# A change to a kernel

A Trainium2 kernel in raw Bass. Each change is traced through the code before it is run; then its result is given, and at the end why.

## The inputs

From the reference program:

~~~python
kernel_name = 'mk_conv_seq_d1_conv_nhwc512_08b3f2'
_drawn_inputs = setup_inputs
def setup_inputs(seed: int = 0):
    np.random.seed(seed)
    _w = jnp.asarray
    def _rec_inputs():
        import jax
        import jax.numpy as jnp
        _gk = jax.random.key(seed)
        x = 7.22e-05 + 1 * jax.random.normal(jax.random.fold_in(_gk, 1), (16, 32, 32, 512), jnp.float32)
        return x
    x = _rec_inputs()
    def _L0_conv_setup():
        import jax, jax.numpy as jnp
        import numpy as np
        CH = 512
        HEADS = 8
        HEAD_CH = 64
        HIDDEN = HEADS * HEAD_CH
        GROUPS = 32
        EPS = 1e-05
        def group_norm(x, scale, offset):
            b, h, w, c = x.shape
            xg = x.reshape(b, h, w, GROUPS, c // GROUPS)
            mean = jnp.mean(xg, axis=(1, 2, 4), keepdims=True)
            var = jnp.var(xg, axis=(1, 2, 4), keepdims=True)
            xg = (xg - mean) * jax.lax.rsqrt(var + EPS)
            return xg.reshape(b, h, w, c) * scale + offset
        key = jax.random.key(seed)
        ks = jax.random.split(key, 6)
        x = jax.random.normal(ks[0], (16, 32, 32, CH), dtype=jnp.float32)
        gn_scale = jnp.ones((CH,), dtype=jnp.float32)
        gn_offset = jnp.zeros((CH,), dtype=jnp.float32)
        w_qkv = jax.random.normal(ks[1], (CH, 3 * HIDDEN), dtype=jnp.float32) * 0.02
        w_out = jax.random.normal(ks[2], (HIDDEN, CH), dtype=jnp.float32) * 0.02
        b_out = jax.random.normal(ks[3], (CH,), dtype=jnp.float32) * 0.02
        return {'x': x, 'gn_scale': gn_scale, 'gn_offset': gn_offset, 'w_qkv': w_qkv, 'w_out': w_out, 'b_out': b_out}
    _L0_conv_all = _L0_conv_setup()
    _L0_conv_in = {k: v for k, v in _L0_conv_all.items() if k in ('gn_scale', 'gn_offset', 'w_qkv', 'w_out', 'b_out', )}
    del _L0_conv_all
    return {
        "x": x,
        "L0_conv_gn_scale": _L0_conv_in["gn_scale"],
        "L0_conv_gn_offset": _L0_conv_in["gn_offset"],
        "L0_conv_w_qkv": _L0_conv_in["w_qkv"],
        "L0_conv_w_out": _L0_conv_in["w_out"],
        "L0_conv_b_out": _L0_conv_in["b_out"],
    }
def setup_inputs(seed=0):
    import zlib
    import numpy as np
    out = dict(_drawn_inputs(seed))
    spreads = {'L0_conv_gn_scale': (1.0, 0.6), 'L0_conv_gn_offset': (0.0, 0.742)}
    factors = {'L0_conv_b_out': 3.014}
    for name, (base, spread) in spreads.items():
        noise = np.random.default_rng([zlib.crc32(name.encode()), seed]).standard_normal(out[name].shape)
        drawn = base * np.exp(spread * noise) if base else spread * noise
        out[name] = jnp.asarray(drawn.astype(out[name].dtype))
    for name, factor in factors.items():
        out[name] = (out[name] * factor).astype(out[name].dtype)
    return out
~~~

## The kernel

This version passes the check below. Parts that the changes do not touch are left out, as marked.

~~~python
import numpy as np
import concourse.bass as bass
from concourse import mybir
from contextlib import ExitStack
F32, F16, I32 = mybir.dt.float32, mybir.dt.float16, mybir.dt.int32
ACT = mybir.ActivationFunctionType
ALU = mybir.AluOpType
AX = mybir.AxisListType
P = 128
B, TOK, CH = 16, 1024, 512
HEADS, HD = 8, 64
GROUP = 16
EPS = 1e-5
CC = CH // P
TB = TOK // P
HALF = 512
VW = 130
LO = HD + 1
PV_COLS = 3 * (LO + HD) + LO
UNITS = 64
TOP = 2.0 ** 14
ROWC = 2.0 ** 15
PLACED = 6 * 16
SHIFT_UP = 8 * float(np.log(2.0))
EXPONENT = 0x7F800000
RSQRT_GUESS = float(0x5F3759DF)
NEWTON = 3
PIECES = 2 * CC
NORMED_MAX = float(GROUP * TOK) ** 0.5
Q_SCALE, K_SCALE, V_SCALE = 3, 4, 5
DVE_STEPS = 7
TOPS_PER_W = [3, 2, 3, 2, 3, 2, 2, 1]
def head_slot(pair, hh):
    return (pair % 2) * 2 + hh
def rows_of(hh):
    return slice(hh * HD, hh * HD + HD)
def v_slot(head):
    return head + 4 if head < 4 else head - 4
def head_tops(pair, hh):
    maxima = [("max", pair, hh, qb, kh) for qb in range(TB) for kh in range(2)]
    return maxima[:10] + [("shift", pair, hh, 0)] + maxima[10:] + [("shift", pair, hh, 1)]
def top_uses(step, u, last=False):
    w, hh = u % 8, u // 8
    if last and step == 3 and hh == 1:
        return []
    done = sum(TOPS_PER_W[:w])
    return head_tops(*((step, 1) if hh == 0 else ((step + 1) % 4, 0)))[done:done + TOPS_PER_W[w]]
TOPS_SINCE_SHIFT = (7, sum(TOPS_PER_W[:4]))
SIDE = [
    {0: "qk", 1: ("ot", 2, 0), 2: "qk", 3: ("ot", 2, 1), 4: "qk", 5: "qk", 6: ("ot", 3, 0),
     7: ("ot", 3, 1), 8: "out", 10: "out", 12: "out", 13: "out", 14: "out", 15: "out"},
    {0: "qk", 1: "xt", 2: "qk", 3: "xt", 4: "qk", 5: "xt", 6: "qk", 7: "xt", 8: "xt", 9: "xt", 10: "xt",
     11: "xt", 13: "out", 14: "out"},
    {0: ("ot", 0, 0), 1: ("ot", 0, 1), 2: "mean", 3: "qk", 4: "var", 5: "qk", 6: "qk", 7: "qk", 12: "v",
     13: "v", 14: "v"},
    {0: "qk", 1: ("ot", 1, 0), 2: "qk", 3: ("ot", 1, 1), 4: "qk", 5: "qk", 8: "v", 10: "v", 12: "v",
     13: "v", 14: "v"},
]
TOPS_AHEAD = [[1, 0], [0, 0]]
TOP_PLACES = [[(1, 2, 3), (2, 2, 3)], [(0, 1, 3), (1, 1, 3)]]
PLACE_AT = 10
SPLIT = ("qk", "v", "out")
def side_uses(step, u, first=False, last=False):
    kind = SIDE[step].get(u)
    if kind is None:
        return []
    if kind[0] == "ot":
        return [] if first and step == 0 else [kind]
    n = sum(k == kind for at, k in SIDE[step].items() if at < u)
    if kind == "qk":
        return [] if last and step == 3 else [("qk", (step + 1) % 4, "qk"[n % 2], n // 2)]
    if kind == "out":
        return [] if first else [("out", n + (list(SIDE[0].values()).count("out") if step == 1 else 0))]
    if last:
        return []
    if kind == "v":
        n += list(SIDE[2].values()).count("v") if step == 3 else 0
    return [(kind, n)]
def side_before(step, u, first=False, last=False):
    if u > 0:
        return side_uses(step, u - 1, first, last)
    return side_uses(step - 1, 15, first, last) if step > 0 else []
def follows_split(step, u, first=False, last=False):
    return any(use[0] in SPLIT for use in side_before(step, u, first, last))
def image_of(use, b, step):
    if use[0] in ("xt", "mean", "var", "v") or (use[0] == "qk" and step == 3):
        return b + 1
    if use[0] == "out" or (use[0] == "ot" and step == 0):
        return b - 1
    return b
def image_before(use, b, step, u):
    return image_of(use, b, step if u > 0 else step - 1)
SIDE_PROLOGUE = ([("xt", t) for t in range(TB)] + [("mean", 0), ("var", 0)]
                 + [("qk", 0, "qk"[i % 2], i // 2) for i in range(4)] + [("v", t) for t in range(TB)])
PROLOGUE = (SIDE_PROLOGUE[:-TB]
            + [use for t in range(TB) for use in [("v", t)] + head_tops(0, 0)[9 * t // 4:9 * (t + 1) // 4]])
EPILOGUE = [("ot", pair, half) for pair in (2, 3) for half in (0, 1)] + [("out", t) for t in range(TB)]
IMAGE_USES = [x for s in range(4) for u in range(16) for x in side_uses(s, u)]
HI_PARTS = ("qk", "v", "ot")
class Count:
    PER_IMAGE = {"side": len(IMAGE_USES), "hi": sum(x[0] in HI_PARTS for x in IMAGE_USES),
                 "top": HEADS * 18, "shifts": 2 * HEADS}
    def __init__(self, side=0, hi=0, top=0, shifts=0, mark=None):
        self.side, self.hi, self.top, self.shifts, self.top_bank = side, hi, top, shifts, 0
        self.mark = dict(mark or {"qk": 0, "v": 0, "ot": 0})
    def passed(self, use):
        if use[0] in ("max", "shift"):
            self.top = self.top + 1
            self.top_bank = 1 - self.top_bank
            if use[0] == "shift":
                self.shifts = self.shifts + 1
            return
        self.side = self.side + 1
        self.hi = self.hi + (use[0] in HI_PARTS)
        if use[0] in self.mark:
            self.mark[use[0]] = self.side
    def later(self, images):
        n = {name: images * per for name, per in self.PER_IMAGE.items()}
        then = Count(self.side + n["side"], self.hi + n["hi"], self.top + n["top"], self.shifts + n["shifts"],
                     {kind: at + n["side"] for kind, at in self.mark.items()})
        then.top_bank = self.top_bank
        return then
def wait(eng, sem, count):
    if not isinstance(count, int) or count > 0:
        eng.wait_ge(sem, count)
def conv_attention(nc, x, gamma, beta, w_qkv, w_out, b_out, out):
    x_blocks = x.rearrange("b h w c -> (b h w) c").rearrange("(n p) c -> n p c", p=P)
    out_blocks = out.rearrange("b h w c -> (b h w) c").rearrange("(n p) c -> n p c", p=P)
    ctx = ExitStack()
    with ctx:
        def sb(name, shape, dt):
            return ctx.enter_context(nc.sbuf_tensor(name, shape, dt))
        def ps(name, shape, dt):
            return ctx.enter_context(nc.psum_tensor(name, shape, dt))
        def sem(name):
            return ctx.enter_context(nc.semaphore(name))
        ident32 = sb("ident32", [P, P], F32)
        ident16 = sb("ident16", [P, P], F16)
        group_mean = sb("group_mean", [P, P], F32)
        gam = sb("gam", [P, CC], F32)
        bet = sb("bet", [P, CC], F32)
        bias = sb("bias", [P, CH], F32)
# ... lines 143 to 155 left out
        work = sb("work", [P, 6 * TOK], F32)
# ... lines 157 to 173 left out
        V = sb("V", [P, TB, 12, VW], F16)
        mx = sb("mx", [P, 2, TB, 2], F32)
        mx8 = sb("mx8", [P, TB], F32)
        ms = sb("ms", [P, 2, TB], F16)
        P32 = sb("P32", [P, 2, 2 * HALF], F32)
        Ph = sb("Ph", [P, 4, 2 * HALF], F16)
        Pl = sb("Pl", [P, 4, 2 * HALF], F16)
        pv_sum = sb("pv_sum", [P, 2, 4, LO + HD], F32)
        den = sb("den", [P, 2, 4], F32)
        O32 = sb("O32", [P, 2, TB, P], F32)
        OT = sb("OT", [P, 2, CC, TOK], F16)
        res = sb("res", [P, 4, CH], F32)
# ... lines 186 to 190 left out
        ST = ps("ST", [P, 2, 2 * HALF], F32)
        PV = ps("PV", [P, 512], F32)
        SD = ps("SD", [P, 512], F32)
        TP = ps("TP", [P, 2, 512], F32)
# ... lines 195 to 208 left out
        side_filled = sem("side_filled")
# ... lines 210 to 224 left out
        xn_lo = sem("xn_lo")
        v_moved = sem("v_moved")
        mx8_ready = sem("mx8_ready")
        shift_ready = sem("shift_ready")
        scores_ready = sem("scores_ready")
        exp_done = sem("exp_done")
        lo_dve = sem("lo_dve")
        lo_pool = sem("lo_pool")
        pv_done = sem("pv_done")
        pv_out = sem("pv_out")
        den_ready = sem("den_ready")
        o_normed = sem("o_normed")
        def wait_placed(eng, pairs):
            for hh in range(2):
                wait(eng, placed[hh], PLACED * pairs)
        block = ctx.enter_context(nc.Block())
        @block.sync
        def _(sp):
            sp.dma_start(w_stage, w_qkv.rearrange("(c p) n -> p c n", p=P)).then_inc(w_loaded, 16)
            sp.dma_start(wo_stage, w_out.rearrange("(c p) n -> p c n", p=P)).then_inc(w_loaded, 16)
            sp.dma_start(gam[:], gamma.rearrange("(c p) -> p c", p=P), allow_slow_non_contiguous=True).then_inc(w_loaded, 16)
            sp.dma_start(bet[:], beta.rearrange("(c p) -> p c", p=P), allow_slow_non_contiguous=True).then_inc(w_loaded, 16)
            sp.dma_start(bias[:], b_out.rearrange("(o c) -> o c", o=1).to_broadcast([P, CH])
                         ).then_inc(w_loaded, 16)
            def load_x(image, t, filled):
                src = x_blocks[bass.ds(sp.snap(image * TB + t), 1)].rearrange("o p c -> p (o c)")
                wait(sp, side_filled, filled)
                sp.dma_start(x_in[:, t % 2, :], src).then_inc(x_loaded[t % 2], 16)
            def load_res(image, t):
                src = x_blocks[bass.ds(sp.snap(image * TB + t), 1)].rearrange("o p c -> p (o c)")
                wait(sp, stored[t % 4], 32 * image + 16 * (t // 4))
                sp.dma_start(res[:, t % 4, :], src).then_inc(res_loaded[t % 4], 16)
            def store(image, t, drained):
                dst = out_blocks[bass.ds(sp.snap(image * TB + t), 1)].rearrange("o p c -> p (o c)")
                wait(sp, side_drained, drained)
                sp.dma_start(dst, res[:, t % 4, :]).then_inc(stored[t % 4], 16)
            def place(pair, cnt):
                sp.wait_ge(side_drained, cnt.mark["qk"])
                for hh in range(2):
                    r, other, slot = rows_of(hh), rows_of(1 - hh), head_slot(pair, hh)
                    q_hi, k_hi = QK_hi[r, pair % 2, 0, :], QK_hi[r, pair % 2, 1, :]
                    for dst, src in ((Q1[r, slot, :], q_hi), (K1[r, slot, :], k_hi),
                                     (Q1[other, slot, :], q_hi), (K1[other, slot, :], QK_lo[r, 1, :]),
                                     (Q2[r, slot, :], QK_lo[r, 0, :]), (K2[r, slot, :], k_hi)):
                        sp.dma_start(dst, src).then_inc(placed[hh], 16)
            def step(b, s, cnt, first=False, last=False):
                filled = []
                if s == 2:
                    for t in range(4):
                        load_res(b, t)
                for u in range(16):
                    for use in side_uses(s, u, first, last):
                        cnt.passed(use)
                        if use[0] == "xt":
                            filled.append(cnt.side)
                            if use[1] < TB - 2:
                                load_x(b + 1, use[1] + 2, filled[use[1]])
                        if use[0] == "out":
                            store(b - 1, use[1], cnt.side)
                            if use[1] < 4:
                                load_res(b - 1, use[1] + 4)
                    if s == 0 and u == 9 and not last:
                        load_x(b + 1, 0, cnt.side)
                        load_x(b + 1, 1, cnt.side)
                    if u == PLACE_AT and not (last and s == 3):
                        place((s + 1) % 4, cnt)
            cnt = Count()
            for use in SIDE_PROLOGUE:
                cnt.passed(use)
                if use[0] == "xt":
                    load_x(0, use[1], use[1] - 1)
                if use == ("qk", 0, "k", 1):
                    place(0, cnt)
            step(0, 0, cnt, first=True)
            step(0, 1, cnt, first=True)
            with nc.Fori(0, B - 2, engines=[sp.engine], hint_back_edge=True) as b:
                now = cnt.later(b)
                step(b, 2, now)
                step(b, 3, now)
                step(b + 1, 0, now)
                step(b + 1, 1, now)
            now = cnt.later(B - 2)
            step(B - 2, 2, now)
            step(B - 2, 3, now)
            for s in range(4):
                step(B - 1, s, now, last=True)
            for use in EPILOGUE:
                now.passed(use)
                if use[0] == "out":
                    store(B - 1, use[1], now.side)
                    if use[1] < 4:
                        load_res(B - 1, use[1] + 4)
            for t in range(4):
                sp.wait_ge(stored[t], 32 * B)
        @block.gpsimd
        def _(pool):
            nc.gpsimd.memset(ident32[:], 0.0).then_inc(const_ready, 1)
            nc.gpsimd.memset(group_mean[:], 1.0 / GROUP).then_inc(const_ready, 1)
            pool.wait_ge(const_ready, 2)
            nc.gpsimd.affine_select(out=ident32[:], in_=ident32[:], compare_op=ALU.not_equal, fill=1.0, base=0,
                                    pattern=[[-1, P]], channel_multiplier=1).then_inc(const_ready, 1)
            grouped = group_mean[:].rearrange("p (g c) -> p g c", c=GROUP)
            nc.gpsimd.affine_select(out=grouped, in_=grouped, compare_op=ALU.is_ge, fill=0.0, base=0,
                                    pattern=[[-GROUP, P // GROUP], [0, GROUP]], channel_multiplier=1
                                    ).then_inc(const_ready, 1)
            pool.wait_ge(const_ready, 4)
            nc.gpsimd.affine_select(out=grouped, in_=grouped, compare_op=ALU.is_ge, fill=0.0, base=GROUP - 1,
# ... lines 332 to 334 left out
            nc.gpsimd.partition_all_reduce(top[:, 0:3], red[:, 0:3], P, bass.bass_isa.ReduceOp.max
                                           ).then_inc(maxima_out, 1)
            pool.wait_ge(setup_done, 1)
            def newton(image):
                n = 4 * NEWTON * image
                pool.wait_ge(guess_ready, image + 1)
                for i in range(0, 4 * NEWTON, 4):
                    nc.gpsimd.tensor_tensor(nt[:, 0, :], root, root, ALU.mult).then_inc(newton_step, 1)
                    pool.wait_ge(newton_step, n + i + 1)
                    nc.gpsimd.tensor_tensor(nt[:, 1, :], nt[:, 0, :], half_v, ALU.mult).then_inc(newton_step, 1)
                    pool.wait_ge(newton_step, n + i + 2)
                    nc.gpsimd.tensor_tensor(nt[:, 0, :], three_halves, nt[:, 1, :], ALU.subtract
                                            ).then_inc(newton_step, 1)
                    pool.wait_ge(newton_step, n + i + 3)
                    nc.gpsimd.tensor_tensor(root, root, nt[:, 0, :], ALU.mult).then_inc(newton_step, 1)
                    pool.wait_ge(newton_step, n + i + 4)
            def low_xn(image, i):
                c, tokens = i % CC, bass.ts(i // CC, HALF)
                pool.wait_ge(xn_hi, PIECES * image + i + 1)
                nc.gpsimd.tensor_tensor(xn[:, 1, c, tokens], xT[:, c, tokens], xn[:, 0, c, tokens],
                                        ALU.subtract).then_inc(xn_lo, 1)
            def add_bias(image, t):
                pool.wait_ge(res_loaded[t % 4], 32 * image + 16 * (t // 4) + 16)
                nc.gpsimd.tensor_tensor(res[:, t % 4, :], res[:, t % 4, :], bias[:], ALU.add
                                        ).then_inc(res_biased, 1)
            def low_probs(b, v):
                pool.wait_ge(exp_done, UNITS * b + v + 1)
                wait(pool, pv_done, UNITS * b + v - 3)
                nc.gpsimd.tensor_tensor(Pl[:, v % 4, :], P32[:, v % 2, :], Ph[:, v % 4, :], ALU.subtract
                                        ).then_inc(lo_pool, 1)
            def normalise(b, half):
                pool.wait_ge(den_ready, 16 * b + half + 1)
                pair, hh, q = half // 4 % 4, half // 2 % 2, half % 2
                nc.gpsimd.tensor_tensor(O32[:, pair % 2, 4 * q:4 * q + 4, rows_of(hh)],
                                        pv_sum[:, half % 2, :, 0:HD],
                                        den[:, half % 2, :].unsqueeze(2).to_broadcast([P, 4, HD]), ALU.mult
                                        ).then_inc(o_normed, 1)
            LATE_BIAS = {(0, 12): 4, (0, 14): 5, (0, 15): 6, (1, 2): 7}
            def step(b, s, first=False, last=False):
                for u in range(16):
                    v = 16 * s + u
                    if v % 2 == 0 and not (first and v == 0):
                        low_probs(b, v - 1)
                    if v % 4 == 1 and not (first and v == 1):
                        normalise(b, v // 4 - 1)
                    if s == 2 and u == 5 and not last:
                        newton(b + 1)
                    if s == 2 and 8 <= u and not last:
                        low_xn(b + 1, u - 8)
                    if s == 3 and u < 4:
                        add_bias(b, u)
                    if (s, u) in LATE_BIAS and not first:
                        add_bias(b - 1, LATE_BIAS[s, u])
            newton(0)
            for i in range(PIECES):
                low_xn(0, i)
            step(0, 0, first=True)
            step(0, 1, first=True)
            with nc.Fori(0, B - 2, engines=[pool.engine], hint_back_edge=True) as b:
                step(b, 2)
                step(b, 3)
                step(b + 1, 0)
                step(b + 1, 1)
            step(B - 2, 2)
            step(B - 2, 3)
            for s in range(4):
                step(B - 1, s, last=True)
            low_probs(B - 1, UNITS - 1)
            normalise(B - 1, 15)
            for t in range(4, 8):
                add_bias(B - 1, t)
        @block.scalar
        def _(act):
            def side(use, image, cnt):
                if use[0] in HI_PARTS or use[0] == "xt":
                    act.wait_ge(side_filled, cnt.side + 1)
                if use[0] == "qk":
                    _, pair, which, half = use
                    wait_placed(act, 4 * image + pair - 1)
                    i, col = (0, Q_SCALE) if which == "q" else (1, K_SCALE)
                    nc.scalar.activation(QK_hi[:, pair % 2, i, bass.ts(half, HALF)], SD[:], ACT.Identity,
                                         scale=sc[:, col:col + 1]).then_inc(side_hi, 1)
                if use[0] == "v":
                    wait(act, v_moved, image)
                    nc.scalar.activation(V[:, use[1], 4:12, 0:HD],
                                         SD[:].rearrange("p (h d) -> p h d", d=HD), ACT.Identity,
                                         scale=sc[:, V_SCALE:V_SCALE + 1]).then_inc(side_hi, 1)
                if use[0] == "xt":
                    wait(act, xn_lo, PIECES * image)
                    wait(act, xn_hi, PIECES * image)
                    nc.scalar.activation(xT[:, :, bass.ts(use[1], P)], SD[:].rearrange("p (c n) -> p c n", c=CC),
                                         ACT.Copy).then_inc(side_drained, 1)
                if use[0] == "ot":
                    _, pair, half = use
                    nc.scalar.activation(OT[:, 0, pair, bass.ts(half, HALF)], SD[:], ACT.Copy
                                         ).then_inc(side_hi, 1)
                cnt.passed(use)
            def silu_parts(image, i):
                c, tokens = i % CC, bass.ts(i // CC, HALF)
                act.wait_ge(coef_ready, image + 1)
                wait(act, xn_f32, PIECES * image + i - 1)
                nc.scalar.activation(z[:, i % 2], xT[:, c, tokens], ACT.Identity, scale=az[:, c:c + 1],
                                     bias=bz[:, c:c + 1])
                nc.scalar.activation(th[:, i % 2], xT[:, c, tokens], ACT.Tanh, scale=ah[:, c:c + 1],
                                     bias=bh[:, c:c + 1]).then_inc(silu_ready, 1)
            def exponentials(b, v):
                act.wait_ge(scores_ready, UNITS * b + v + 1)
                if v % 2 == 0:
                    wait(act, lo_dve, 32 * b + v // 2)
                else:
                    wait(act, lo_pool, 32 * b + v // 2)
                nc.scalar.activation(P32[:, v % 2, :], ST[:, v % 2, :], ACT.Exp, scale=cns[:, 0:1])
                wait(act, pv_done, UNITS * b + v - 3)
                nc.scalar.activation(Ph[:, v % 4, :], ST[:, v % 2, :], ACT.Exp, scale=cns[:, 0:1]
                                     ).then_inc(exp_done, 1)
            def sums_out(b, half):
                act.wait_ge(pv_done, UNITS * b + 4 * half + 4)
                wait(act, o_normed, 16 * b + half - 1)
                nc.scalar.activation(pv_sum[:, half % 2].rearrange("p q c -> p (q c)")[:, 0:PV_COLS],
                                     PV[:, 0:PV_COLS], ACT.Copy).then_inc(pv_out, 1)
            def step(b, s, cnt, first=False, last=False):
                for u in range(16):
                    v = 16 * s + u
                    for use in side_before(s, u, first, last):
                        side(use, image_before(use, b, s, u), cnt)
                    exponentials(b, v)
                    if v % 4 == 1 and not (first and v == 1):
                        sums_out(b, v // 4 - 1)
                    if s == 2 and 7 <= u < 15 and not last:
                        silu_parts(b + 1, u - 7)
            cnt = Count()
            for use in PROLOGUE[:TB]:
                side(use, 0, cnt)
            act.wait_ge(wq_ready, 1)
            nc.scalar.activation(w_abs, wq[:, 0], ACT.Abs).then_inc(w_abs_ready, 1)
            act.wait_ge(setup_done, 1)
            for use in SIDE_PROLOGUE[TB:]:
                side(use, 0, cnt)
                if use[0] == "var":
                    for i in range(PIECES):
                        silu_parts(0, i)
# ... lines 476 to 488 left out
            sums_out(B - 1, 15)
            for use in EPILOGUE:
                side(use, B - 1, now)
        @block.vector
        def _(dve):
            steps = [0]
            def then(ins):
                steps[0] += 1
                ins.then_inc(setup_step, 1)
                dve.wait_ge(setup_step, steps[0])
            def scale_of(dst, inverse, size):
                n = size.shape[1]
                then(nc.vector.tensor_scalar(size, size, 1e-30, None, ALU.max))
                then(nc.vector.tensor_scalar(pw[:, 0:n].bitcast(I32), size.bitcast(I32), EXPONENT, None,
                                             ALU.bitwise_and))
                then(nc.vector.tensor_scalar(inverse, pw[:, 0:n], 1.0 / TOP, None, ALU.mult))
                then(nc.vector.reciprocal(dst, inverse))
            def side(use, image, cnt):
                kind = use[0]
                if kind == "xt":
                    cnt.passed(use)
                    return
                dve.wait_ge(side_filled, cnt.side + 1)
                if kind in HI_PARTS:
                    dve.wait_ge(side_hi, cnt.hi + 1)
                if kind == "qk":
                    _, pair, which, half = use
                    cols = bass.ts(half, HALF)
                    wait_placed(dve, 4 * image + pair)
                    i, col = (0, Q_SCALE) if which == "q" else (1, K_SCALE)
                    nc.vector.scalar_tensor_tensor(out=QK_lo[:, i, cols], in0=SD[:], scalar=sc[:, col:col + 1],
                                                   in1=QK_hi[:, pair % 2, i, cols], op0=ALU.mult,
                                                   op1=ALU.subtract).then_inc(side_drained, 1)
                if kind == "v":
                    wait(dve, v_moved, image)
                    nc.vector.scalar_tensor_tensor(
                        out=V[:, use[1], 4:12, LO:LO + HD], in0=SD[:].rearrange("p (h d) -> p h d", d=HD),
                        scalar=sc[:, V_SCALE:V_SCALE + 1], in1=V[:, use[1], 4:12, 0:HD],
                        op0=ALU.mult, op1=ALU.subtract).then_inc(side_drained, 1)
                if kind == "ot":
                    _, pair, half = use
                    cols = bass.ts(half, HALF)
                    nc.vector.tensor_tensor(OT[:, 1, pair, cols], SD[:], OT[:, 0, pair, cols],
                                            ALU.subtract).then_inc(side_drained, 1)
                if kind == "out":
                    dve.wait_ge(res_biased, TB * image + use[1] + 1)
                    nc.vector.scalar_tensor_tensor(out=res[:, use[1] % 4, :], in0=SD[:],
                                                   scalar=cns[:, 1:2], in1=res[:, use[1] % 4, :],
                                                   op0=ALU.mult, op1=ALU.add).then_inc(side_drained, 1)
                if kind == "mean":
                    n = DVE_STEPS * image
                    nc.vector.tensor_copy(gmean, SD[:, 0:CC]).then_inc(side_drained, 1)
# ... lines 541 to 545 left out
                    nc.vector.tensor_tensor(vd, dev2, mv[:, :, 1], ALU.add).then_inc(dev_ready, 1)
                if kind == "var":
                    n = DVE_STEPS * image + 2
                    nc.vector.tensor_scalar(veps, SD[:, 0:CC], EPS, None, ALU.add
# ... lines 550 to 558 left out
            def shifts(hh, half, cnt):
                blocks = slice(4 * half, 4 * half + 4)
                dve.wait_ge(top_drained, cnt.top)
                nc.vector.tensor_reduce(mx8[:, blocks], mx[:, hh, blocks], AX.X, ALU.max).then_inc(mx8_ready, 1)
                dve.wait_ge(mx8_ready, cnt.shifts + 1)
                nc.vector.tensor_scalar(ms[:, hh, blocks], mx8[:, blocks], cns[:, 3:4], -1.0 / (HD * ROWC),
                                        ALU.subtract, ALU.mult).then_inc(shift_ready, 1)
            def top_use(use, cnt):
                dve.wait_ge(top_filled, cnt.top + 1)
                if use[0] == "max":
                    _, pair, hh, qb, kh = use
                    nc.vector.reduce_max(mx[:, hh, qb, kh:kh + 1], TP[:, cnt.top_bank], AX.X
                                         ).then_inc(top_drained, 1)
                else:
                    _, pair, hh, half = use
                    r = rows_of(1 - hh)
                    nc.vector.tensor_copy(Q2[r, head_slot(pair, hh), bass.ts(half, HALF)], TP[r, cnt.top_bank]
                                          ).then_inc(top_drained, 1)
                cnt.passed(use)
                if use[0] == "max" and use[3:] in ((3, 1), (7, 1)):
                    shifts(use[2], use[3] // 4, cnt)
            def channel_stats(image, i, cnt):
                dve.wait_ge(side_drained, cnt.side)
                c, half = i // 2, i % 2
                stats = nc.vector.bn_stats(st[:, c, 6 * half:6 * half + 6], xT[:, c, bass.ts(half, HALF)])
                if i == 7:
                    stats.then_inc(bn_done, 1)
            def aggregate(image):
                for c in range(CC):
                    aggr = nc.vector.bn_aggr(mv[:, c, :], st[:, c, :])
                aggr.then_inc(chan_stats, 1)
                dve.wait_ge(chan_stats, image + 1)
            def coefficients(image):
                n = DVE_STEPS * image + 3
                dve.wait_ge(newton_step, 4 * NEWTON * (image + 1))
                nc.vector.tensor_tensor(a_c, gam[:], root, ALU.mult).then_inc(dve_step, 1)
                dve.wait_ge(dve_step, n + 1)
                nc.vector.tensor_tensor(ma_c, gmean, a_c, ALU.mult).then_inc(dve_step, 1)
                dve.wait_ge(dve_step, n + 2)
                nc.vector.tensor_tensor(b_c, bet[:], ma_c, ALU.subtract).then_inc(dve_step, 1)
                dve.wait_ge(dve_step, n + 3)
                nc.vector.tensor_scalar(ah, a_c, 0.5, None, ALU.mult)
                nc.vector.tensor_scalar(bh, b_c, 0.5, None, ALU.mult).then_inc(dve_step, 1)
                dve.wait_ge(dve_step, n + 4)
                nc.vector.tensor_scalar(az, ah, sc[:, 2:3], None, ALU.mult)
                nc.vector.tensor_scalar(bz, bh, sc[:, 2:3], None, ALU.mult).then_inc(coef_ready, 1)
            def silu(image, i):
                c, tokens = i % CC, bass.ts(i // CC, HALF)
                dve.wait_ge(silu_ready, PIECES * image + i + 1)
                nc.vector.scalar_tensor_tensor(out=xT[:, c, tokens], in0=th[:, i % 2], scalar=1.0, in1=z[:, i % 2],
                                               op0=ALU.add, op1=ALU.mult).then_inc(xn_f32, 1)
                dve.wait_ge(xn_f32, PIECES * image + i + 1)
                nc.vector.tensor_copy(xn[:, 0, c, tokens], xT[:, c, tokens]).then_inc(xn_hi, 1)
            def low_probs(b, v):
                dve.wait_ge(exp_done, UNITS * b + v + 1)
                wait(dve, pv_done, UNITS * b + v - 3)
                nc.vector.tensor_tensor(Pl[:, v % 4, :], P32[:, v % 2, :], Ph[:, v % 4, :], ALU.subtract
                                        ).then_inc(lo_dve, 1)
            def sums(b, half):
                dve.wait_ge(pv_out, 16 * b + half + 1)
                nc.vector.reciprocal(den[:, half % 2, :], pv_sum[:, half % 2, :, HD])
                nc.vector.tensor_tensor(pv_sum[:, half % 2, 0:3, 0:HD], pv_sum[:, half % 2, 0:3, 0:HD],
                                        pv_sum[:, half % 2, 0:3, LO:LO + HD], ALU.add).then_inc(den_ready, 1)
            def move_v(b, cnt):
                wait(dve, pv_done, UNITS * b)
                dve.wait_ge(side_drained, cnt.side)
                nc.vector.tensor_copy(V[:, :, 0:4, :], V[:, :, 8:12, :]).then_inc(v_moved, 1)
            def step(b, s, cnt, first=False, last=False):
                for u in range(16):
                    v = 16 * s + u
                    for use in side_before(s, u, first, last):
                        side(use, image_before(use, b, s, u), cnt)
                    tops = top_uses(s, u, last)
                    late = follows_split(s, u, first, last)
                    ahead = TOPS_AHEAD[u % 8 == 7][late]
                    for use in tops[:ahead]:
                        top_use(use, cnt)
                    if v % 2 == 1:
                        low_probs(b, v - 1)
                    for use in tops[ahead:]:
                        top_use(use, cnt)
                    if v % 4 == 1 and not (first and v == 1):
                        sums(b, v // 4 - 1)
                    if s == 0 and u == 7:
                        move_v(b, cnt)
                    if s == 1 and u >= 12 and not last:
                        channel_stats(b + 1, 2 * u - 24, cnt)
                        channel_stats(b + 1, 2 * u - 23, cnt)
                    if s == 2 and not last:
                        if u == 1:
                            aggregate(b + 1)
                        if u == 6:
                            coefficients(b + 1)
                        if u >= 8:
                            silu(b + 1, u - 8)
            nc.vector.memset(K2[:], ROWC)
            nc.vector.memset(three_halves, 1.5)
            dve.wait_ge(const_ready, 5)
            nc.vector.tensor_copy(ident16[:], ident32[:])
            dve.wait_ge(w_loaded, 16 * 5)
            then(nc.vector.tensor_reduce(red[:, 0:1], w_stage, AX.XY, ALU.max, apply_absolute_value=True))
            then(nc.vector.tensor_reduce(red[:, 1:2], wo_stage, AX.XY, ALU.max, apply_absolute_value=True))
            then(nc.vector.scalar_tensor_tensor(out=absg[:], in0=gam[:], scalar=-1.0, in1=gam[:],
                                                op0=ALU.mult, op1=ALU.max))
            then(nc.vector.scalar_tensor_tensor(out=absb[:], in0=bet[:], scalar=-1.0, in1=bet[:],
                                                op0=ALU.mult, op1=ALU.max))
            then(nc.vector.scalar_tensor_tensor(out=bound[:], in0=absg[:], scalar=NORMED_MAX, in1=absb[:],
                                                op0=ALU.mult, op1=ALU.add))
            nc.vector.tensor_reduce(red[:, 2:3], bound[:], AX.X, ALU.max).then_inc(maxima_in, 1)
            dve.wait_ge(maxima_out, 1)
            scale_of(sc[:, 0:3], inv[:, 0:3], top[:, 0:3])
            nc.vector.tensor_scalar(bound16[:], bound[:], sc[:, 2:3], None, ALU.mult)
            nc.vector.tensor_scalar(wq[:, 0], w_stage, sc[:, 0:1], None, ALU.mult).then_inc(wq_ready, 1)
            dve.wait_ge(wq_ready, 1)
            then(nc.vector.scalar_tensor_tensor(out=wq[:, 1], in0=w_stage, scalar=sc[:, 0:1], in1=wq[:, 0],
                                                op0=ALU.mult, op1=ALU.subtract))
            then(nc.vector.tensor_scalar(wo[:, 0], wo_stage, sc[:, 1:2], None, ALU.mult))
            then(nc.vector.scalar_tensor_tensor(out=wo[:, 1], in0=wo_stage, scalar=sc[:, 1:2], in1=wo[:, 0],
                                                op0=ALU.mult, op1=ALU.subtract))
            nc.vector.memset(V[:, :, :, HD:LO], 1.0)
            nc.vector.memset(V[:, :, :, VW - 1:VW], 0.0)
            cnt = Count()
            for use in PROLOGUE[:TB]:
                side(use, 0, cnt)
            for i in range(8):
                channel_stats(0, i, cnt)
            dve.wait_ge(bn_done, 1)
            aggregate(0)
            dve.wait_ge(bound_out, 1)
            for i in range(3):
                then(nc.vector.tensor_reduce(top[:, 3 + i:4 + i], bound_psum[:, i, :], AX.X, ALU.max))
            scale_of(sc[:, 3:6], inv[:, 3:6], top[:, 3:6])
            then(nc.vector.tensor_scalar(tot[:, 0:3], inv[:, 3:6], inv[:, 0:1], inv[:, 2:3], ALU.mult, ALU.mult))
            then(nc.vector.tensor_scalar(cns[:, 0:1], tot[:, 0:1], tot[:, 1:2], HD ** -0.5, ALU.mult, ALU.mult))
            then(nc.vector.tensor_scalar(cns[:, 1:2], tot[:, 2:3], inv[:, 1:2], None, ALU.mult))
            then(nc.vector.reciprocal(cns[:, 2:3], cns[:, 0:1]))
            nc.vector.tensor_scalar(cns[:, 3:4], cns[:, 2:3], SHIFT_UP, None, ALU.mult).then_inc(setup_done, 1)
            dve.wait_ge(setup_done, 1)
            for use in PROLOGUE[TB:]:
                if use[0] in ("max", "shift"):
                    top_use(use, cnt)
                else:
                    side(use, 0, cnt)
                if use[0] == "var":
                    coefficients(0)
                    for i in range(PIECES):
# ... lines 705 to 718 left out
            sums(B - 1, 15)
            for use in EPILOGUE:
                side(use, B - 1, now)
        @block.tensor
        def _(pe):
            PASSES = [(c, i, j) for c in range(CC) for i, j in ((0, 0), (0, 1), (1, 0))]
            def three_passes(stationary, moving, part):
                for c, i, j in PASSES if part is None else PASSES[:6] if part == 0 else PASSES[6:]:
                    ins = nc.tensor.matmul(SD[:], stationary(i, c), moving(j, c),
                                           start=(c == 0 and i + j == 0), stop=(c == CC - 1 and i == 1))
                return ins
            def top_use(use, cnt):
                bank = cnt.top_bank
                wait(pe, top_drained, cnt.top - 1)
                if use[0] == "max":
                    _, pair, hh, qb, kh = use
                    r = rows_of(hh)
                    if qb == kh == 0:
                        wait(pe, side_drained, cnt.mark["qk"])
                    ins = nc.tensor.matmul(TP[:, bank], QK_hi[r, pair % 2, 0, bass.ts(qb, P)],
                                           QK_hi[r, pair % 2, 1, bass.ts(kh, HALF)],
                                           start=True, stop=True)
                else:
                    _, pair, hh, half = use
                    pe.wait_ge(shift_ready, cnt.shifts + 1)
# ... lines 744 to 749 left out
            def side(use, image, cnt, part=None):
                kind = use[0]
                if part != 1:
                    wait(pe, side_drained, cnt.side)
                if kind in ("qk", "v") and part != 1:
                    half = use[3] if kind == "qk" else use[1] // 4
                    pe.wait_ge(xn_lo, PIECES * image + CC * (half + 1))
                if kind == "qk":
                    _, pair, which, half = use
                    col = pair * P + (0 if which == "q" else CH)
                    ins = three_passes(lambda i, c: wq[:, i, c, col:col + P],
                                       lambda j, c: xn[:, j, c, bass.ts(half, HALF)], part)
# ... lines 762 to 764 left out
                if kind == "out":
                    if part != 1:
                        pe.wait_ge(side_drained, cnt.mark["ot"])
                    ins = three_passes(lambda i, c: OT[:, i, c, bass.ts(use[1], P)],
                                       lambda j, c: wo[:, j, c, :], part)
                if part == 0:
                    return
                if kind == "ot":
                    _, pair, half = use
                    pe.wait_ge(o_normed, 16 * image + 4 * (pair + 1))
                    for i in range(4):
                        ins = nc.tensor.transpose(SD[:, bass.ts(i, P)], O32[:, pair % 2, 4 * half + i, :],
                                                  ident32[:])
                if kind == "xt":
                    t = use[1]
                    pe.wait_ge(x_loaded[t % 2], 16 * (TB // 2 * image + t // 2 + 1))
                    for c in range(CC):
                        ins = nc.tensor.transpose(SD[:, bass.ts(c, P)], x_in[:, t % 2, bass.ts(c, P)],
                                                  ident32[:])
                if kind == "mean":
                    pe.wait_ge(chan_stats, image + 1)
                    ins = nc.tensor.matmul(SD[:, 0:CC], group_mean[:], mv[:, :, 0], start=True, stop=True)
                if kind == "var":
                    pe.wait_ge(dev_ready, image + 1)
                    ins = nc.tensor.matmul(SD[:, 0:CC], group_mean[:], vd, start=True, stop=True)
# ... lines 790 to 807 left out
            def times_v(b, v, i, cnt):
                head, kp = v // 8, v % 4
                if i == 0:
                    pe.wait_ge(exp_done, UNITS * b + v + 1)
                    if v % 2 == 0:
                        pe.wait_ge(lo_dve, 32 * b + v // 2 + 1)
                    else:
                        pe.wait_ge(lo_pool, 32 * b + v // 2 + 1)
                    if kp == 0:
# ... lines 817 to 822 left out
                for qb in range(4):
# ... lines 824 to 831 left out
                    for n, (cols, stationary, moving) in enumerate(products):
                        ins = nc.tensor.matmul(PV[:, cols], stationary, moving, start=kb == qb == n == 0,
                                               stop=kb == TB - 1, skip_group_check=True)
                if i == 1:
                    ins.then_inc(pv_done, 1)
            def step(b, s, cnt, first=False, last=False):
                for u in range(16):
                    v = 16 * s + u
                    sides, tops = side_uses(s, u, first, last), top_uses(s, u, last)
                    before = (b, v - 2) if v >= 2 else (b - 1, UNITS + v - 2)
                    scores(b, v, 0, cnt)
                    scores(b, v, 1, cnt)
                    late = follows_split(s, u, first, last)
                    place = TOP_PLACES[u % 8 == 7][late]
                    for use in tops[:place[0]]:
                        top_use(use, cnt)
                    if not (first and v < 2):
                        times_v(*before, 0, cnt)
                        times_v(*before, 1, cnt)
                    for use in tops[place[0]:place[1]]:
                        top_use(use, cnt)
                    for use in sides:
                        if use[0] in SPLIT:
                            side(use, image_of(use, b, s), cnt, part=0)
                    for use in tops[place[1]:place[2]]:
                        top_use(use, cnt)
                    for use in sides:
                        side(use, image_of(use, b, s), cnt, part=1 if use[0] in SPLIT else None)
                    for use in tops[place[2]:]:
                        top_use(use, cnt)
            cnt = Count()
            pe.wait_ge(const_ready, 5)
            for use in PROLOGUE[:TB]:
                side(use, 0, cnt)
            pe.wait_ge(w_abs_ready, 1)
# ... lines 867 to 872 left out
            pe.wait_ge(setup_done, 1)
            for use in PROLOGUE[TB:]:
                if use[0] in ("max", "shift"):
                    top_use(use, cnt)
                else:
                    side(use, 0, cnt)
            step(0, 0, cnt, first=True)
# ... lines 880 to 891 left out
            for v in (UNITS - 2, UNITS - 1):
                times_v(B - 1, v, 0, now)
                times_v(B - 1, v, 1, now)
            for use in EPILOGUE:
                side(use, B - 1, now)
_INS = ["x", "L0_conv_gn_scale", "L0_conv_gn_offset", "L0_conv_w_qkv", "L0_conv_w_out", "L0_conv_b_out"]
def kernel(**inputs):
    import concourse.bacc as bacc
    from concourse.bass_utils import run_bass_kernel_spmd as run
    nc = bacc.Bacc("TRN2", target_bir_lowering=False, num_devices=1)
    arrays, args = {}, []
    for name in _INS:
        a = np.ascontiguousarray(inputs[name])
        arrays[f"in_{name}"] = a
        args.append(nc.dram_tensor(f"in_{name}", a.shape, mybir.dt.from_np(a.dtype), kind="ExternalInput").ap())
    args.append(nc.dram_tensor("out_0", (B, 32, 32, CH), F32, kind="ExternalOutput").ap())
    conv_attention(nc, *args)
    return run(nc, [arrays], core_ids=[0]).results[0]["out_0"]
~~~

## The check

Each version is built for the chip and then run in the instruction-level simulator with its race detector on. The run must end, and the outputs must be finite and agree with the reference within bounds. A version can fail by a data race, a semaphore race, a deadlock, NaN or inf, wrong values, a read of memory that it has not written, or a refusal by the build. The simulator fills memory that was never written with NaN and refuses most reads of bytes that still belong to an earlier tile.

## Change 1, to the kernel above

~~~diff
--- before.py
+++ after.py
@@ -47,13 +47,13 @@
     return head_tops(*((step, 1) if hh == 0 else ((step + 1) % 4, 0)))[done:done + TOPS_PER_W[w]]
 TOPS_SINCE_SHIFT = (7, sum(TOPS_PER_W[:4]))
 SIDE = [
-    {0: "qk", 1: ("ot", 2, 0), 2: "qk", 3: ("ot", 2, 1), 4: "qk", 5: "qk", 6: ("ot", 3, 0),
-     7: ("ot", 3, 1), 8: "out", 10: "out", 12: "out", 13: "out", 14: "out", 15: "out"},
-    {0: "qk", 1: "xt", 2: "qk", 3: "xt", 4: "qk", 5: "xt", 6: "qk", 7: "xt", 8: "xt", 9: "xt", 10: "xt",
-     11: "xt", 13: "out", 14: "out"},
-    {0: ("ot", 0, 0), 1: ("ot", 0, 1), 2: "mean", 3: "qk", 4: "var", 5: "qk", 6: "qk", 7: "qk", 12: "v",
-     13: "v", 14: "v"},
-    {0: "qk", 1: ("ot", 1, 0), 2: "qk", 3: ("ot", 1, 1), 4: "qk", 5: "qk", 8: "v", 10: "v", 12: "v",
+    {0: "qk", 2: "qk", 3: ("ot", 3, 0), 4: "qk", 5: ("ot", 3, 1), 6: "qk", 8: "out", 9: "xt", 10: "out", 11: "xt",
+     12: "out", 13: "xt", 14: "out", 15: "xt"},
+    {0: "qk", 1: "xt", 2: "qk", 3: "xt", 4: "qk", 5: "xt", 6: "qk", 7: "xt", 8: "out", 10: "out", 12: "out",
+     13: "mean", 14: "out", 15: "var"},
+    {0: "qk", 1: ("ot", 0, 0), 2: "qk", 3: ("ot", 0, 1), 4: "qk", 6: "qk", 7: ("ot", 1, 0), 9: ("ot", 1, 1),
+     12: "v", 14: "v"},
+    {0: "qk", 2: "qk", 3: ("ot", 2, 0), 4: "qk", 5: ("ot", 2, 1), 6: "qk", 8: "v", 9: "v", 10: "v", 12: "v",
      13: "v", 14: "v"},
 ]
 TOPS_AHEAD = [[1, 0], [0, 0]]
@@ -75,6 +75,8 @@
         return []
     if kind == "v":
         n += list(SIDE[2].values()).count("v") if step == 3 else 0
+    if kind == "xt":
+        n += list(SIDE[0].values()).count("xt") if step == 1 else 0
     return [(kind, n)]
 def side_before(step, u, first=False, last=False):
     if u > 0:
@@ -94,7 +96,7 @@
                  + [("qk", 0, "qk"[i % 2], i // 2) for i in range(4)] + [("v", t) for t in range(TB)])
 PROLOGUE = (SIDE_PROLOGUE[:-TB]
             + [use for t in range(TB) for use in [("v", t)] + head_tops(0, 0)[9 * t // 4:9 * (t + 1) // 4]])
-EPILOGUE = [("ot", pair, half) for pair in (2, 3) for half in (0, 1)] + [("out", t) for t in range(TB)]
+EPILOGUE = [("ot", 3, half) for half in (0, 1)] + [("out", t) for t in range(TB)]
 IMAGE_USES = [x for s in range(4) for u in range(16) for x in side_uses(s, u)]
 HI_PARTS = ("qk", "v", "ot")
 class Count:
@@ -267,8 +269,10 @@
                                      (Q1[other, slot, :], q_hi), (K1[other, slot, :], QK_lo[r, 1, :]),
                                      (Q2[r, slot, :], QK_lo[r, 0, :]), (K2[r, slot, :], k_hi)):
                         sp.dma_start(dst, src).then_inc(placed[hh], 16)
+            filled = []
             def step(b, s, cnt, first=False, last=False):
-                filled = []
+                if s == 0:
+                    filled.clear()
                 if s == 2:
                     for t in range(4):
                         load_res(b, t)
@@ -283,7 +287,7 @@
                             store(b - 1, use[1], cnt.side)
                             if use[1] < 4:
                                 load_res(b - 1, use[1] + 4)
-                    if s == 0 and u == 9 and not last:
+                    if s == 0 and u == 6 and not last:
                         load_x(b + 1, 0, cnt.side)
                         load_x(b + 1, 1, cnt.side)
                     if u == PLACE_AT and not (last and s == 3):
@@ -377,7 +381,7 @@
                         low_probs(b, v - 1)
                     if v % 4 == 1 and not (first and v == 1):
                         normalise(b, v // 4 - 1)
-                    if s == 2 and u == 5 and not last:
+                    if s == 2 and u == 1 and not last:
                         newton(b + 1)
                     if s == 2 and 8 <= u and not last:
                         low_xn(b + 1, u - 8)
@@ -641,13 +645,13 @@
                         sums(b, v // 4 - 1)
                     if s == 0 and u == 7:
                         move_v(b, cnt)
-                    if s == 1 and u >= 12 and not last:
-                        channel_stats(b + 1, 2 * u - 24, cnt)
-                        channel_stats(b + 1, 2 * u - 23, cnt)
+                    if s == 1 and 8 <= u < 12 and not last:
+                        channel_stats(b + 1, 2 * u - 16, cnt)
+                        channel_stats(b + 1, 2 * u - 15, cnt)
+                    if s == 1 and u == 12 and not last:
+                        aggregate(b + 1)
                     if s == 2 and not last:
-                        if u == 1:
-                            aggregate(b + 1)
-                        if u == 6:
+                        if u == 4:
                             coefficients(b + 1)
                         if u >= 8:
                             silu(b + 1, u - 8)
~~~

### Trace

1. The hunks in order.
 - `SIDE`: new places for qk, ot, xt, mean, var, v and out (SD bank, `side_filled`, `side_drained`).
 - `side_uses`: xt in step 1 adds step 0's count.
 - `EPILOGUE`: only ot of pair 3.
 - SP: `filled` moves out of `step` and is cleared at s == 0; `load_x` for tiles 0 and 1 moves from u 9 to 6.
 - Pool: `newton` moves from u 5 to 1 in step 2.
 - DVE: `channel_stats` runs at step 1 u 8..11, `aggregate` at step 1 u 12, `coefficients` at step 2 u 4.

2. Tallies per image.
 - qk: 4 in each step.
 - xt: step 0 at 9, 11, 13, 15; step 1 at 1, 3, 5, 7. With the offset the indices are 0..3 and 4..7.
 - out: 4 + 4, the second four offset by `list(SIDE[0].values()).count("out")` = 4.
 - v: 2 in step 2 plus 6 in step 3. ot: pair 3 in step 0, pairs 0 and 1 in step 2, pair 2 in step 3.
 - `image_of` gives b − 1 for ot in step 0 only, which now means pair 3. The epilogue of image 15 then needs just pair 3, since pair 2 runs in step 3 even when `last`.

3. Step borders. `SIDE[0][15]` is xt and `SIDE[1][15]` is var, both drained at u 0 of the next step. `side_before` fetches `side_uses(step - 1, 15, ...)` and `image_before` uses step − 1, so xt and var keep image b + 1. The border between steps 1 and 2 is also the `Fori` border. DVE and ACT hold a `cnt` without var there, PE and SP one with it; each engine has its own, and the body returns each to the same phase plus one image. `SIDE[3]` has no 15, so u 0 of step 0 has nothing to lose. The loop lines of ACT, DVE and PE are left out; SP's and Pool's show the pattern.

4. x loads. Could x_in be overwritten early? At u 6 SP waits on `side_filled` through that qk, later than xt 6 and 7 of the previous image on PE. Tile 2 waits for `filled[0]` (u 9), tile 4 for `filled[2]` (u 13), tile 6 for `filled[4]` (step 1 u 1), tile 7 for `filled[5]` (u 3). `filled` survives from step 0 to step 1 and is cleared at the next s == 0, also within the loop body. Each x_loaded parity has one load in flight, because tile t + 2 waits for the transposes of t. Whether x_in shares `work` with z or th is left out; even so, the qk before the load waited for `xn_lo` of all eight pieces of image b, which follows those reads.

5. xT. ACT writes tile 0 of image b + 1 from step 0 u 10. It waits for `xn_lo` and `xn_hi` at `PIECES * image` = 8(b + 1), so the pieces of images 0..b have been read by DVE and Pool. The last of them come at step 2 u 15 of image b − 1.

6. Statistics. At step 1 u 8 DVE has passed xt 7, and `dve.wait_ge(side_drained, cnt.side)` covers ACT's drain of it. Indices `2 * u - 16` give 0,1 … 6,7. Does `aggregate` at u 12 read `st` before `bn_stats` at u 11 has landed? The Trainium skill's Vector engine page warns that a same-engine read after write needs a semaphore, and no bn_done wait stands in the loop. At u 12 there are three tops, list entries 10, 11, 12. PE fills the third only after `wait(pe, top_drained, cnt.top - 1)`, which covers the first. That first one is a DVE instruction issued after the last `bn_stats`, and DVE waits on `top_filled` for the third before `aggregate`. The checked code already lets a later DVE increment stand for an earlier write (`ah` without an increment, then `bh` with one, before `az` reads `ah`). The chain therefore holds, though more thinly than over the old gap.

7. mean, var, newton.
 - PE's mean at u 13 waits for `chan_stats` from DVE's u 12, which needs only PE's u 12 tops.
 - DVE drains mean at u 14 and raises dev_ready; PE's var is at u 15; DVE drains it at step 2 u 0.
 - Pool's `newton` at u 1 waits for guess_ready after its own `normalise(b, 7)`.
 - DVE's `coefficients` at u 4 waits for newton's 12 steps; ACT reads them at u 7 behind `coef_ready`.
 - dve_step keeps its order 2, 1, 4, so `DVE_STEPS` stays 7. Earlier readers of the coefficient tiles ended with the previous image's silu, for which DVE waited on `silu_ready`.

8. O32 and ot.
 - Slot 0: ot of pair 0 is now at step 2 u 1 and 3, while half 8 (pair 2) is normalised at v = 37, u 5. DVE drains ot (0,1) at u 4, before `sums(b, 8)` raises the `den_ready` that Pool needs, so the transposes have ended.
 - Slot 1: pair 1's ot at step 2 u 7 and 9 precedes half 12 at v = 53. Pair 3's ot at step 0 u 3 and 5 precedes half 4 at v = 21.
 - Readiness: pair 2 at step 3 u 3 needs half 11, normalised at v = 49 (u 1). Its PV ends in PE's u 1, and neither DVE's nor Pool's u 1 waits on PE's u 3. Pair 3 at step 0 u 3 needs half 15, at v = 1.

9. OT and out. The first out at step 0 u 8 waits for `cnt.mark["ot"]`, set by ot (3,1) at u 5. The next writer, ot (0,0) at step 2 u 1, follows the last out (step 1 u 14) in PE order and through `side_filled`; the PSUM page says matmuls start and complete in program order.

10. Residual tiles. Pool's bias 6 at (0,15) needs out 2 (PE u 12, DVE u 13) stored and row 6 loaded; bias 7 at (1,2) needs out 3 (PE u 14, DVE u 15). Outs 0..3 rely on biases from step 3, so no ring forms. Out 4 at step 1 u 8 needs the bias from (0,12). SP's blocking waits all point to earlier work: at u 10 it stores out 1, reloads the slot, then places. The pair placed then is used in the next step.

11. qk, v and tops. The last qk is at u 6 in every step, drained by DVE at u 7, before the tops of the next pair at u 8 and before `place` at u 10. In step 2 that also precedes `silu` writing xn at u 8. v 0 at u 12 needs four low pieces (u 8..11), as at its old place. `move_v` at step 0 u 7 follows every v of step 3.

12. Order of tops. Both PE and DVE compute `late` from the new SIDE. Late units put at most two tops ahead of `times_v`, and a top waits only for the drain two tops back; DVE's `low_probs(v - 1)` waits for `pv_done` through unit v − 5. No cycle appears. SD stays serial: each side waits for `side_drained` through the previous one, so the two engines that raise it alternate in order.

13. Weighing. Counts, borders, buffer reuse and waits agree. The riskiest new access is `aggregate` reading `st` one unit after `bn_stats`; `wait(pe, top_drained, cnt.top - 1)` with DVE's `top_filled` wait closes it. The forecast is a pass, with remaining doubt about the lines left out and that indirect chain.

Verdict before the run: it passes the check (chance of passing: 85 in 100).

### Result

The version passed the check. It also gave the right result on a Trainium2 chip.

## Why change 1 passed

A near version failed with a data race:

~~~text
RaceCondition: Single-core race (core 0)
READ(work) without proper synchronization with prior op WRITE(work) that updates x_loaded0 to 112, but this READ only waited on x_loaded0 >= 96. The prior op is SDMA packets on HWDGE queue of SP (qSPDynamicHW) engines 0,1,2,3,4,5,6,7,8,9,10,11,12,13,14,15 (#41 on engine 0).
Prior Instruction I-106 :  SP DMACopy wait:S[side_filled]>=29 out=[dt.float32@work_set+4096:[[6144, 128], [1, 512]]] in=[dt.float32@in_x_set+786432:[[512, 128], [1, 512]]] queue=qSPDynamicHW mode=Copy oob_is_err=True cce_op=AluOpType.bypass single_packet=False ant_dge_precooked=True  update:S[x_loaded0]+=16
[cut]
~~~

From that version to this one:

~~~diff
--- before.py
+++ after.py
@@ -76,4 +76,6 @@
     if kind == "v":
         n += list(SIDE[2].values()).count("v") if step == 3 else 0
+    if kind == "xt":
+        n += list(SIDE[0].values()).count("xt") if step == 1 else 0
     return [(kind, n)]
 def side_before(step, u, first=False, last=False):
@@ -268,6 +270,8 @@
                                      (Q2[r, slot, :], QK_lo[r, 0, :]), (K2[r, slot, :], k_hi)):
                         sp.dma_start(dst, src).then_inc(placed[hh], 16)
+            filled = []
             def step(b, s, cnt, first=False, last=False):
-                filled = []
+                if s == 0:
+                    filled.clear()
                 if s == 2:
                     for t in range(4):
~~~

The weak spot is the split of the eight xt uses over two steps. `side_uses` numbers a use within its own step, so step 1 would restart at 0. `n += list(SIDE[0].values()).count("xt") if step == 1 else 0` turns its four into 4 to 7. PE's wait, `16 * (TB // 2 * image + t // 2 + 1)`, then asks `x_loaded[0]` for 112 at tile 4 of image 1.

The near version lacks that line. Its message fits exactly: `side_filled` 29 is 22 prologue uses, four qk and three xt, so the blamed load is the one issued after xt 2. Offset 786432 over 128 × 512 is block 12, tile 4 of image 1, which raises `x_loaded0` from 96 to 112. PE had waited for 96 at xt 2. The racing read is likely the first xt of step 1, numbered 0 again, whose own wait is only 80; the message does not name it.

The `filled` hunk is the companion: with indices 4 and 5, `filled[use[1]]` in a list renewed each step would index past its end (not run). Cleared only at `s == 0`, it still holds step 0's counts.

That this read must wait for the load's full count, 112 here, comes from the message and agrees with the DMA page of the Trainium skill.

The trace in hindsight. The forecast was right. Step 2 decided it: it derived indices 0..3 and 4..7 from the offset. Step 4 followed `filled` across the steps with the right places. Neither worked out PE's 112 at tile 4, the value the near version missed. Step 13 named `aggregate` reading `st` as the riskiest access rather than this.

One printed step is too strong. Step 12 says that a top waits only for the drain two tops back. In the code a max with `qb == kh == 0` also waits for `side_drained` at `cnt.mark["qk"]`, and a shift also waits for `shift_ready` at `cnt.shifts + 1`; the shift at u 7 stands ahead of `times_v` in a late unit. These waits point to earlier work as well, so the conclusion that no cycle appears still fits the run.

The message shows the load landing in `work`, which answers step 4's remark that sharing was left out for x_in; it does not place z or th. Steps 3 and 7 lean on left-out loop and mean/var lines, step 6 partly on the older code. The run and the chip's right result fit step 6's chain, but do not prove it.

To carry over. When uses of one kind are split over two steps, recompute the index in the second step, then check the semaphore count its read waits for and any list subscripted by that index.
